# A change to a kernel

A Trainium2 kernel in raw Bass. Each change is traced through the code before it is run; then its result is given, and at the end why.

## The kernel

This version passes the check below. Parts that the changes do not touch are left out, as marked.

~~~python
import math
from contextlib import ExitStack
import concourse.bass as bass
from concourse import mybir
ALU = mybir.AluOpType
ACT = mybir.ActivationFunctionType
AXIS_FREE = mybir.AxisListType.X
F32 = mybir.dt.float32
F16 = mybir.dt.float16
BF16 = mybir.dt.bfloat16
I32 = mybir.dt.int32
I8 = mybir.dt.int8
F8 = mybir.dt.float8e4
REDUCE_MAX = bass.bass_isa.ReduceOp.max
P = 128
F = 256
FC = F // P
H = 4
DH = F // H
DV = DH + 1
PAIRS = H // 2
CHUNK = 256
KT = CHUNK // P
QG = 512
QT = QG // P
CLIP = 10.0
SCALE = float(DH) ** -0.5
RAW_CLIP = CLIP / SCALE
EXP_BIAS = CLIP - 6 * math.log(2.0)
SOURCE_BIAS = 12 * math.log(2.0)
EPS = 1e-5
SLOPE = 0.2
ONE_IN_F8 = 56.0
FACTORS = 4
MINUS_DST = 2
RATIO = 3
DMA = 16
def allocators(nc, ctx, phase):
    def sb(name, shape, dt):
        return ctx.enter_context(nc.sbuf_tensor(f"{phase}_{name}", shape, dt))
    def ps(name, shape, dt):
        return ctx.enter_context(nc.psum_tensor(f"{phase}_{name}", shape, dt))
    def sem(name):
        return ctx.enter_context(nc.semaphore(f"{phase}_{name}"))
    return sb, ps, sem
def hold(engine, semaphore, value, held):
    engine.wait_ge(semaphore, value)
    engine.sem_inc(held, 1)
class Scratch:
    def __init__(self, nc, B, N):
        NT = N // P
        self.q = nc.dram_tensor("q_split", [B, PAIRS, 2, P, N], F16, kind="Internal")
        self.k = nc.dram_tensor("k_split", [B, PAIRS, 2, P, N], F16, kind="Internal")
        self.v = nc.dram_tensor("v_split", [B, H, P, NT * 2 * DV], F16, kind="Internal")
        self.v32 = nc.dram_tensor("v_whole", [B, H, P, NT * DV], F32, kind="Internal")
        self.ctx = nc.dram_tensor("context", [B, N, F], F32, kind="Internal")
        self.x1 = nc.dram_tensor("x_layer1", [B, N, F], F32, kind="Internal")
        self.v1 = nc.dram_tensor("v1_ones", [B, H, P, NT * DV], F32, kind="Internal")
        self.e = nc.dram_tensor("edge_terms", [B, P, NT * 2 * H], F32, kind="Internal")
        self.src = nc.dram_tensor("src_rows", [B * H * NT, P], F32, kind="Internal")
        self.factors = nc.dram_tensor("factors", [B, H, P, FACTORS * NT], F32, kind="Internal")
# ... lines 62 to 76 left out
    def for_layer0(self, nc, ctx, N):
        sb, ps, sem = allocators(nc, ctx, "layer0")
        self.clip_mask = sb("clip_mask", [P, N // P, N], I8)
        self.wqT = sb("wqT", [P, FC, F], F32)
        self.wkT = sb("wkT", [P, FC, F], F32)
        self.wvT = sb("wvT", [P, FC, F], F32)
        self.bq = sb("bq", [P, PAIRS], F32)
        self.bk = sb("bk", [P, PAIRS], F32)
        self.bv = sb("bv", [P, F], F32)
    def for_layer1(self, nc, ctx, N):
        sb, ps, sem = allocators(nc, ctx, "layer1")
        self.no_edge = sb("no_edge", [P, N], I8)
# ... lines 89 to 106 left out
        def _(sp):
            for m, name in enumerate(("Wq", "Wk", "Wv", "Wo")):
                sp.dma_start(raw[:, m], w[name].rearrange("(c p) f -> p c f", p=P)).then_inc(raw_loaded, DMA)
            sp.dma_start(c.w1[:, :, 0:F], w["W"].rearrange("(c p) f -> p c f", p=P)).then_inc(w1_loaded, DMA)
            sp.dma_start(a_rows[:].rearrange("p s d -> p (s d)"), w["a"].partition_broadcast(P)).then_inc(w1_loaded, DMA)
            for dst, name in ((c.bv, "bv"), (c.bo, "bo"), (c.gamma, "gamma"), (c.beta, "beta")):
                sp.dma_start(dst[:], w[name].partition_broadcast(P)).then_inc(rows_loaded, DMA)
            with nc.allow_non_contiguous_dma(reason="two small bias columns"):
                for dst, name in ((c.bq, "bq"), (c.bk, "bk")):
                    sp.dma_start(dst[:], w[name].rearrange("(c p) -> p c", p=P)).then_inc(rows_loaded, DMA)
            hold(sp, rows_loaded, 6 * DMA, sp_held)
# ... lines 118 to 131 left out
        def _(pe):
            pe.wait_ge(raw_loaded, 4 * DMA)
            pe.wait_ge(ident_ready, 1)
            for m in range(4):
                for oc in range(FC):
                    for fc in range(FC):
                        mm = nc.tensor.transpose(turned[m][:, fc, oc * P:(oc + 1) * P],
                                                 raw[:, m, oc, fc * P:(fc + 1) * P], c.ident[:])
                mm.then_inc(turned_ready, 1)
        @block.scalar
        def _(act):
            for m, dst in enumerate((c.wqT, c.wkT, c.wvT, c.woT)):
                act.wait_ge(turned_ready, m + 1)
                nc.scalar.copy(dst[:], turned[m][:]).then_inc(copied, 1)
            act.wait_ge(copied, 4)
# ... lines 147 to 163 left out
def project_layer0(nc, c, s, x, adj, B, N):
    NT = N // P
    STEP = 512
    TT = STEP // P
    ITERATIONS = B * N // (2 * STEP)
    ROWS = NT // ITERATIONS
    assert ROWS * ITERATIONS == NT
    HALF = 8
    HALVES = NT // HALF
    x_steps = x.rearrange("b n f -> (b n) f").rearrange("(i t p) f -> i p t f", p=P, t=TT)
    adj_rows = adj.rearrange("(i p) j -> i p j", p=P)
    STEPS = N // STEP
# ... lines 176 to 214 left out
            def load_x(b, st):
                i = st % 2
                hold(sp, x_turned, STEPS * b + st, sp_held)
                at = x_steps[bass.ds(STEPS * b + st, 1)].rearrange("o p t f -> (o p) t f")
                sp.dma_start(x_in[i][:], at).then_inc(x_loaded[i], DMA)
            def load_adj(row):
                sp.dma_start(adj_in[:], adj_rows[bass.ds(row, 1)].rearrange("o p j -> (o p) j")
                             ).then_inc(adj_loaded, DMA)
# ... lines 223 to 274 left out
            def turn_x(n, i):
                n, i = n + i // 2, i % 2
                pe.wait_ge(x_loaded[i], DMA * (n + 1))
                if not (isinstance(n, int) and n == 0 and i == 0):
                    pe.wait_ge(xT_ready, 2 * n + i)
                for fc in range(FC):
                    for t in range(TT):
                        mm = nc.tensor.transpose(xT_ps[:, fc, t * P:(t + 1) * P],
                                                 x_in[i][:, t, fc * P:(fc + 1) * P], c.ident[:])
                mm.then_inc(x_turned, 1)
            def turn_masks(n, r, half):
                count = HALVES * (ROWS * n + r) + half
                pe.wait_ge(adj_coded, 1 + ROWS * n + r + 1)
                pe.wait_ge(mask_ready, 2 + 2 * count)
                for j in range(HALF):
                    col = (half * HALF + j) * P
                    mm = nc.tensor.transpose(code_ps[half % 2][:, j, :], code[:, col:col + P], c.ident16[:])
                mm.then_inc(mask_turned, 1)
# ... lines 293 to 323 left out
            def copy_x(n, i):
                n, i = n + i // 2, i % 2
                act.wait_ge(x_turned, 1 + 2 * n + i + 1)
                nc.scalar.copy(xT[i][:], xT_ps[:]).then_inc(xT_ready, 1)
# ... lines 328 to 349 left out
            def code_row(row):
                dve.wait_ge(adj_loaded, DMA * (row + 1))
                dve.wait_ge(mask_turned, HALVES * (row + 1))
                nc.vector.tensor_scalar(if_zero[:], adj_in[:], 0.0, -2 * RAW_CLIP, ALU.is_equal, ALU.mult
                                        ).then_inc(zeros_ready, 1)
                dve.wait_ge(zeros_ready, row + 1)
                nc.vector.scalar_tensor_tensor(out=code[:], in0=adj_in[:], scalar=0.0, in1=if_zero[:],
                                               op0=ALU.is_gt, op1=ALU.add).then_inc(adj_coded, 1)
            def keep_masks(row, half):
                dve.wait_ge(mask_turned, HALVES * (row + 1) + half + 1)
                tiles = slice(half * HALF, (half + 1) * HALF)
                nc.vector.tensor_scalar(c.clip_mask[:, tiles, bass.ds(row * P, P)], code_ps[half % 2][:],
                                        0.0, RAW_CLIP, ALU.min, ALU.add).then_inc(mask_ready, 1)
                nc.vector.tensor_scalar(c.edge_bytes[:, tiles, bass.ds(row * P, P)], code_ps[half % 2][:],
                                        0.0, ONE_IN_F8, ALU.is_gt, ALU.mult).then_inc(mask_ready, 1)
# ... lines 365 to 388 left out
def attend_layer0(nc, c, s, B, N):
    NQ, NCH = N // QG, N // CHUNK
    HEAD_UNITS = NQ * NCH
    BODY_UNITS = 2 * HEAD_UNITS
    PAIR_COUNT = B * PAIRS
    UNITS = BODY_UNITS * PAIR_COUNT
    GROUPS = 2 * NQ
    NT = N // P
    S_RING, P_RING, O_RING = 2, 8, 4
    AHEAD = 5
    EXP_AHEAD = 4
    MASK_AHEAD = 2
    assert BODY_UNITS % P_RING == 0 and NCH % O_RING == 0 and AHEAD < P_RING and PAIR_COUNT > 2
    with ExitStack() as ctx:
# ... lines 403 to 433 left out
        LEVELS = NCH.bit_length() - 1
        assert NCH == 1 << LEVELS and LEVELS >= 1
        def unit(u):
            return u // HEAD_UNITS, u % HEAD_UNITS // NCH, u % NCH
        SPLIT_BY = [("DVE", "Pool", "DVE", "Pool", "DVE", "PE", "Pool", "DVE",
                     "DVE", "Pool", "DVE", "Pool", "PE", "DVE", "PE", "DVE")[u % 16] for u in range(BODY_UNITS)]
        def rest_count(it, u):
            mine = [x == SPLIT_BY[u] for x in SPLIT_BY]
            ready = {"DVE": rest_dve, "Pool": rest_pool}[SPLIT_BY[u]]
            return ready, sum(mine) * it + sum(mine[:u + 1])
# ... lines 444 to 465 left out
            def store_group(b, h, g):
                hold(sp, context_ready, NQ * (H * b + h) + g + 1, sp_held)
                dst = s.ctx[bass.ds(b, 1), g * QG:(g + 1) * QG, h * DH:(h + 1) * DH]
                sp.dma_start(dst.rearrange("o (t p) d -> p (o t) d", p=P), context[g % 2][:]
                             ).then_inc(context_stored[g % 2], DMA)
            def batch(b, last):
                for h in range(H):
                    for g in range(NQ):
                        if g == 0 and not (last and h == H - 1):
                            load_head(b, h + 1)
                        store_group(b, h, g)
# ... lines 477 to 540 left out
            def exponentials(it, u):
                if u >= BODY_UNITS:
                    it, u = it + 1, u - BODY_UNITS
                act.wait_ge(masked, BODY_UNITS * it + u + 1)
                nc.scalar.activation(probs[u % P_RING][:], probs[u % P_RING][:], ACT.Exp, bias=c.exp_bias[:],
                                     scale=SCALE).then_inc(probs_ready, 1)
            def copy_sums(it, u):
                g = u // NCH
                if u % NCH == 0:
                    act.wait_ge(group_free, GROUPS * it + g + 1)
                act.wait_ge(probs_free, P_RING + BODY_UNITS * it + u + 1)
                nc.scalar.copy(sums[g % 2][:, u % NCH * QT:(u % NCH + 1) * QT, :], o_ps[u % O_RING][:, :, 0:DV]
                               ).then_inc(sums_free, 1)
# ... lines 554 to 565 left out
        def _(dve):
            LATE = 2
            def mask(it, u):
                if u >= BODY_UNITS:
                    it, u = it + 1, u - BODY_UNITS
                hh, g, j = unit(u)
                dve.wait_ge(scores_ready, BODY_UNITS * it + u + 1)
                dve.wait_ge(probs_free, BODY_UNITS * it + u + 1)
                nc.vector.scalar_tensor_tensor(
                    out=probs[u % P_RING][:], in0=s_ps[u % S_RING][:], scalar=-RAW_CLIP,
                    in1=c.clip_mask[:, KT * j:KT * (j + 1), g * QG:(g + 1) * QG],
                    op0=ALU.max, op1=ALU.min).then_inc(masked, 1)
            def take_rest(it, u):
                if SPLIT_BY[u] != "DVE":
                    return
                dve.wait_ge(probs_ready, BODY_UNITS * it + u + 1)
                p = probs[u % P_RING]
                nc.vector.tensor_tensor(rest[u % P_RING][:], p[:], p[:].bitcast(BF16)[:, :, 1::2], ALU.subtract
                                        ).then_inc(rest_dve, 1)
            def invert(it, g):
                dve.wait_ge(sums_free, O_RING + BODY_UNITS * it + NCH * (g + 1))
                nc.vector.reciprocal(inverse[g % 2][:], sums[g % 2][:, :, DH]).then_inc(inverse_ready, 1)
            def iteration(it, last):
                for u in range(BODY_UNITS):
# ... lines 590 to 593 left out
                    if u % NCH == LATE and g >= 0:
                        invert(it, g)
                    elif u % NCH == LATE and not (isinstance(it, int) and it == 0):
                        invert(it - 1, GROUPS - 1)
                if last:
# ... lines 599 to 606 left out
        def _(pool):
            def take_rest(it, u):
                if SPLIT_BY[u] != "Pool":
                    return
                pool.wait_ge(probs_ready, BODY_UNITS * it + u + 1)
                p = probs[u % P_RING]
                nc.gpsimd.tensor_tensor(rest[u % P_RING][:], p[:], p[:].bitcast(BF16)[:, :, 1::2], ALU.subtract
                                        ).then_inc(rest_pool, 1)
# ... lines 615 to 617 left out
                def scale():
                    pool.wait_ge(inverse_ready, count + 1)
                    if not (isinstance(count, int) and count == 0):
                        pool.wait_ge(context_ready, count)
                    nc.gpsimd.tensor_tensor(scaled[:], sums[i][:, :, 0:DH],
                                            inverse[i][:].unsqueeze(2).to_broadcast([P, NCH * QT, DH]), ALU.mult
                                            ).then_inc(group_free, 1)
# ... lines 625 to 639 left out
            def iteration(it, last):
                for u in range(BODY_UNITS):
                    take_rest(it, u)
                    g, place = u // NCH - 1, u % NCH - FIRST_STEP
                    if place < 0 or place > LEVELS or (g < 0 and isinstance(it, int) and it == 0):
                        continue
                    (group_steps(it, g) if g >= 0 else group_steps(it - 1, GROUPS - 1))[place]()
                if last:
                    for step in group_steps(it, GROUPS - 1):
                        step()
            FIRST_STEP = NCH - LEVELS - 1
# ... lines 651 to 655 left out
def finish_layer0(nc, c, s, x, B, N):
    NT = N // P
    TILES = NT // 2
    CHUNKS = TILES // 2
    V1 = F + 2 * H
    with ExitStack() as ctx:
# ... lines 662 to 701 left out
        STORES = 2
# ... lines 703 to 715 left out
            def store_x1(b, i):
                rows = slice(i * TILES * P, (i + 1) * TILES * P)
                hold(sp, out_ready, 2 * b + i + 1, sp_held)
                at = s.x1[bass.ds(b, 1), rows, :].rearrange("o (t p) f -> p (o t) f", p=P)
                sp.dma_start(at, x_out[i][:]).then_inc(x1_stored[i], DMA)
            def store_v1(b, i):
                hold(sp, v1_ready, 2 + TILES * (2 * b + i + 1), sp_held)
                at = s.v1[bass.ds(b, 1), :, :, i * TILES * DV:(i + 1) * TILES * DV]
                sp.dma_start(at.rearrange("o h p w -> p (o h) w"), v1[i][:].rearrange("p h t d -> p h (t d)")
                             ).then_inc(stored[i], DMA)
                at = s.e[bass.ds(b, 1), :, i * TILES * 2 * H:(i + 1) * TILES * 2 * H]
                sp.dma_start(at.rearrange("o p w -> (o p) w"), edge[i][:].rearrange("p t e -> p (t e)")
                             ).then_inc(stored[i], DMA)
# ... lines 729 to 733 left out
            def batch(b):
                load(b + 1, 0)
                store_x1(b, 0)
                if not isinstance(b, int):
                    store_v1(b - 1, 1)
                load(b + 1, 1)
                store_x1(b, 1)
                store_v1(b, 0)
# ... lines 742 to 758 left out
            def add_bo(b, i):
                b, i = b + i // 2, i % 2
                pool.wait_ge(loaded[i], DMA * (b + 1))
                if not (isinstance(b, int) and b == 0):
                    pool.wait_ge(dve_step, 2 * (2 * b + i) - 2)
                nc.gpsimd.tensor_tensor(x_res[i][:], x_in[i][:],
                                        c.bo[:].unsqueeze(1).to_broadcast([P, TILES, F]), ALU.add
                                        ).then_inc(biased, 1)
            def add_beta(b, i):
                b, i = b + i // 2, i % 2
                pool.wait_ge(x1_stored[i], DMA * (b + 1))
                if not (isinstance(b, int) and b == 0 and i == 0):
                    pool.wait_ge(out_turned, CHUNKS * (2 * b + i))
                nc.gpsimd.tensor_tensor(x_out[i][:], x_in[i][:],
                                        c.beta[:].unsqueeze(1).to_broadcast([P, TILES, F]), ALU.add
                                        ).then_inc(shifted, 1)
            def take_rstd(b, i, norm):
                count = 2 * (2 * b + i) + norm + 1
                pool.wait_ge(moments_ready[norm], 2 * b + i + 1)
                nc.gpsimd.tensor_tensor(var_eps[:, norm], moments[:, norm, :, 1], c.eps[:, 0:TILES], ALU.add
                                        ).then_inc(variance_ready, 1)
                pool.wait_ge(variance_ready, count)
                nc.gpsimd.tensor_tensor(rstd[:, norm], var_eps[:, norm], c.minus_half[:, 0:TILES], ALU.pow
                                        ).then_inc(rstd_ready[norm], 1)
            def half(b, i, bo=True, beta=True):
                take_rstd(b, i, 0)
                if beta:
                    add_beta(b, i + 1)
                take_rstd(b, i, 1)
                if bo:
                    add_bo(b, i + 2)
# ... lines 790 to 802 left out
                def turn(k):
                    if k >= 2:
                        pe.wait_ge(turned_copied, CHUNKS * half + k - 1)
                    for fc in range(FC):
                        for t in range(2):
                            mm = nc.tensor.transpose(turn_ps[k % 2][:, fc, t, :],
                                                     context[i][:, 2 * k + t, fc * P:(fc + 1) * P], c.ident[:])
                    mm.then_inc(turned, 1)
                def project(k):
                    pe.wait_ge(turned_copied, CHUNKS * half + k + 1)
                    if not (isinstance(half, int) and half == 0):
                        pe.wait_ge(added, CHUNKS * (half - 1) + k + 1)
                    for t in range(2):
                        for fc in range(FC):
                            mm = nc.tensor.matmul(o_ps[k][:, t, :], contextT[k % 2][:, fc, t, :],
                                                  c.woT[:, fc, :], start=fc == 0, stop=fc == FC - 1)
                    mm.then_inc(projected, 1)
# ... lines 820 to 855 left out
            def front(b, i):
                half = 2 * b + i
                for k in range(CHUNKS):
                    count = CHUNKS * half + k
                    act.wait_ge(turned, count + 1)
                    if not (isinstance(count, int) and count < 2):
                        act.wait_ge(projected, count - 1)
                    nc.scalar.copy(contextT[k % 2][:], turn_ps[k % 2][:]).then_inc(turned_copied, 1)
            def back(b, i):
                half = 2 * b + i
                for k in range(CHUNKS):
                    act.wait_ge(out_turned, CHUNKS * (half + 1) + k + 1)
                    nc.scalar.copy(outT[i][:, k], turn_ps[k % 2][:]).then_inc(out_copied, 1)
                act.wait_ge(stored[i], STORES * DMA * (b + 1))
                for t in range(TILES):
                    act.wait_ge(v1_projected, TILES * half + t + 1)
                    nc.scalar.copy(edge[i][:, t, :], v1_ps[t % 2][:, F:V1])
                    nc.scalar.copy(v1[i][:, :, t, 0:DH], v1_ps[t % 2][:, 0:F].rearrange("p (h d) -> p h d", h=H)
                                   ).then_inc(v1_ready, 1)
            act.wait_ge(ones_ready, 1)
            act.sem_inc(v1_ready, 2)
            front(0, 0)
            if B > 1:
                with act.Fori(0, B - 1) as b:
                    front(b, 1)
                    back(b, 0)
                    front(b + 1, 0)
                    back(b, 1)
            front(B - 1, 1)
            back(B - 1, 0)
            back(B - 1, 1)
        @block.vector
        def _(dve):
            def take_moments(half, norm, source):
                if norm == 0 and not (isinstance(half, int) and half == 0):
                    dve.wait_ge(moments_ready[1], half)
                for t in range(TILES):
                    last = nc.vector.bn_stats(stats[:, t, :], source[:, t, :])
                last.then_inc(stats_ready, 1)
                hold(dve, stats_ready, 2 * half + 1 + norm, held)
                for t in range(TILES):
                    last = nc.vector.bn_aggr(moments[:, norm, t, :], stats[:, t, :])
                last.then_inc(moments_ready[norm], 1)
            def residual(b, i):
                b, i = b + i // 2, i % 2
                half = 2 * b + i
                X = x_res[i]
                dve.wait_ge(biased, half + 1)
                for k in range(CHUNKS):
                    dve.wait_ge(projected, CHUNKS * half + k + 1)
                    nc.vector.tensor_tensor(X[:, 2 * k:2 * k + 2, :], o_ps[k][:], X[:, 2 * k:2 * k + 2, :],
                                            ALU.add).then_inc(added, 1)
                dve.wait_ge(added, CHUNKS * (half + 1))
                take_moments(half, 0, X)
            def first_norm(b, i):
                half = 2 * b + i
                X, G = x_res[i], x_out[i]
                dve.wait_ge(moments_ready[0], half + 1)
                for t in range(TILES):
                    last = nc.vector.scalar_tensor_tensor(
                        out=X[:, t, :], in0=X[:, t, :], scalar=moments[:, 0, t, 0:1], in1=c.gamma[:],
                        op0=ALU.subtract, op1=ALU.mult)
                last.then_inc(dve_step, 1)
                dve.wait_ge(dve_step, 2 * half + 1)
                dve.wait_ge(rstd_ready[0], half + 1)
                dve.wait_ge(shifted, half + 1)
                for t in range(TILES):
                    last = nc.vector.scalar_tensor_tensor(
                        out=G[:, t, :], in0=X[:, t, :], scalar=rstd[:, 0, t:t + 1], in1=G[:, t, :],
                        op0=ALU.mult, op1=ALU.add)
                last.then_inc(dve_step, 1)
                dve.wait_ge(dve_step, 2 * half + 2)
                take_moments(half, 1, G)
            def second_norm(b, i):
                half = 2 * b + i
                G = x_out[i]
                dve.wait_ge(moments_ready[1], half + 1)
                dve.wait_ge(rstd_ready[1], half + 1)
                for t in range(TILES):
                    last = nc.vector.tensor_scalar(G[:, t, :], G[:, t, :], moments[:, 1, t, 0:1],
                                                   rstd[:, 1, t:t + 1], ALU.subtract, ALU.mult)
                last.then_inc(out_ready, 1)
            residual(0, 0)
            with dve.Fori(0, B - 1) as b:
                for i in range(2):
                    first_norm(b, i)
                    second_norm(b, i)
                    residual(b, i + 1)
            first_norm(B - 1, 0)
            second_norm(B - 1, 0)
            residual(B - 1, 1)
            first_norm(B - 1, 1)
            second_norm(B - 1, 1)
def prepare_layer1(nc, c, s, B, N):
    NT = N // P
    COLS = B * H * NT
    BLOCKS = COLS // P
    MM = 512
    with ExitStack() as ctx:
        sb, ps, sem = allocators(nc, ctx, "prepare1")
        edge = sb("edge_all", [P, B, NT, 2 * H], F32)
        highest = sb("highest", [P, B, H], F32)
        top = sb("top", [P, B, H], F32)
        src = sb("src", [P, B, H, NT], F32)
        d = sb("d", [P, B, H, NT], F32)
        total = sb("s_plus", [P, B, H, NT], F32)
        above = sb("s_above", [P, B, H, NT], F32)
        factors = sb("factors", [P, B, H, FACTORS, NT], F32)
        rows = sb("src_rows_sb", [P, BLOCKS, P], F32)
        ones = sb("ones16", [P, P], BF16)
        rows_ps = ps("rows_ps", [P, BLOCKS, P], F32)
        degree = ps("degree", [P, N], F32)
        loaded = sem("edge_loaded")
        highest_ready = sem("highest_ready")
        top_ready = sem("top_ready")
        src_ready = sem("src_ready")
        dve_step = sem("dve_step")
        exponents_ready = sem("exponents_ready")
        exp_ready = sem("exp_ready")
        negated = sem("negated")
        ones_ready = sem("ones_ready")
        degree_ready = sem("degree_ready")
        rows_ready = sem("rows_ready")
        rows_copied = sem("rows_copied")
        no_edge_ready = sem("no_edge_ready")
        stored = sem("stored")
        sp_held = sem("sp_held")
        block = ctx.enter_context(nc.Block())
        @block.sync
        def _(sp):
            sp.dma_start(edge[:].rearrange("p b t e -> p b (t e)"), s.e[:, :, :].rearrange("b p w -> p b w")
                         ).then_inc(loaded, DMA)
            hold(sp, rows_copied, 1, sp_held)
            width = min(P, COLS)
            sp.dma_start(s.src[:, :].rearrange("(k p) w -> p k w", p=width), rows[0:width]).then_inc(stored, DMA)
            hold(sp, negated, 1, sp_held)
            hold(sp, exp_ready, 3, sp_held)
            for b in range(B):
                sp.dma_start(s.factors[b].rearrange("h p w -> p h w"),
                             factors[:, b].rearrange("p h k t -> p h (k t)")).then_inc(stored, DMA)
            hold(sp, stored, (B + 1) * DMA, sp_held)
        @block.gpsimd
        def _(pool):
            nc.gpsimd.memset(ones[:], 1.0).then_inc(ones_ready, 1)
            pool.wait_ge(highest_ready, 1)
            nc.gpsimd.partition_all_reduce(top[:].rearrange("p b h -> p (b h)"),
                                           highest[:].rearrange("p b h -> p (b h)"), P, REDUCE_MAX
                                           ).then_inc(top_ready, 1)
        @block.tensor
        def _(pe):
            pe.wait_ge(ones_ready, 1)
            for j in range(NT):
                for q in range(N // MM):
                    mm = nc.tensor.matmul(degree[:, q * MM:(q + 1) * MM], ones[:],
                                          c.edge_bytes[:, j, q * MM:(q + 1) * MM].bitcast(F8), start=j == 0, stop=j == NT - 1)
            mm.then_inc(degree_ready, 1)
            pe.wait_ge(src_ready, 1)
            for k in range(BLOCKS):
                mm = nc.tensor.transpose(rows_ps[:, k, :],
                                         src[:].rearrange("p b h t -> p (b h t)")[:, k * P:(k + 1) * P], c.ident[:])
            mm.then_inc(rows_ready, 1)
        @block.scalar
        def _(act):
            act.wait_ge(rows_ready, 1)
            nc.scalar.copy(rows[:], rows_ps[:]).then_inc(rows_copied, 1)
            act.wait_ge(exponents_ready, 1)
            for k, source, scale, bias in ((0, d[:], 1.0, c.source_bias[:]), (1, d[:], SLOPE, c.source_bias[:]),
                                           (RATIO, above[:], SLOPE - 1.0, 0.0)):
                nc.scalar.activation(factors[:, :, :, k, :].rearrange("p b h t -> p (b h) t"),
                                     source.rearrange("p b h t -> p (b h) t"), ACT.Exp, bias=bias, scale=scale
                                     ).then_inc(exp_ready, 1)
        @block.vector
        def _(dve):
            dve.wait_ge(loaded, DMA)
            dst = edge[:, :, :, H:2 * H].rearrange("p b t h -> p b h t")
            for b in range(B):
                last = nc.vector.tensor_reduce(highest[:, b], dst[:, b], AXIS_FREE, ALU.max)
            last.then_inc(highest_ready, 1)
            for b in range(B):
                last = nc.vector.tensor_copy(src[:, b], edge[:, b, :, 0:H].rearrange("p t h -> p h t"))
            last.then_inc(src_ready, 1)
            for b in range(B):
                last = nc.vector.tensor_scalar(factors[:, b, :, MINUS_DST, :], dst[:, b], -1.0, None, ALU.mult)
            last.then_inc(negated, 1)
            dve.wait_ge(top_ready, 1)
            dve.wait_ge(src_ready, 1)
            for b in range(B):
                at = top[:, b].unsqueeze(2).to_broadcast([P, H, NT])
                nc.vector.tensor_tensor(d[:, b], dst[:, b], at, ALU.subtract)
                last = nc.vector.tensor_tensor(total[:, b], src[:, b], at, ALU.add)
            last.then_inc(dve_step, 1)
            dve.wait_ge(dve_step, 1)
            nc.vector.tensor_scalar(above[:], total[:], 0.0, None, ALU.max).then_inc(exponents_ready, 1)
            dve.wait_ge(degree_ready, 1)
            nc.vector.tensor_scalar(c.no_edge[:], degree[:], 0.0, ONE_IN_F8, ALU.is_equal, ALU.mult).then_inc(no_edge_ready, 1)
            dve.wait_ge(no_edge_ready, 1)
def attend_layer1(nc, c, s, out, B, N):
    NT = N // P
    TH = NT // 2
    PAIR = 2
    UNITS = NT // PAIR
    BODY_UNITS = H * UNITS
    S_RING, G_RING = 4, 4
    EVICT_AT = G_RING - 2
    BANK_T = 3
    BANKS = -(-NT // BANK_T)
    PSUM_BANKS = 8
    WORDS = N // 4
    LEVELS = NT.bit_length() - 1
    PREP_STEPS = 5 + LEVELS
    assert BODY_UNITS % S_RING == 0 and BODY_UNITS % G_RING == 0 and H * BANKS % PSUM_BANKS == 0 and B > 2
    with ExitStack() as ctx:
        sb, ps, sem = allocators(nc, ctx, "attend1")
        src_row = [sb(f"src_row{i}", [P, N], F32) for i in range(2)]
        factors = [sb(f"factors{i}", [P, FACTORS, NT], F32) for i in range(H)]
        values = [sb(f"values{i}", [P, NT, DV], F32) for i in range(2)]
        product = sb("product", [P, 2, NT, DV], F32)
        high = [sb(f"high{i}", [P, 2, NT, DV], BF16) for i in range(2)]
        low = [sb(f"low{i}", [P, 2, NT, DV], F16) for i in range(2)]
        total = sb("total", [P, TH, DV], F32)
        total_high = [sb(f"total_high{i}", [P, DV], BF16) for i in range(2)]
        total_low = [sb(f"total_low{i}", [P, DV], F16) for i in range(2)]
        sign = [sb(f"sign{i}", [P, PAIR, N], I8) for i in range(S_RING)]
        positive = [sb(f"positive{i}", [P, PAIR, N], I8) for i in range(G_RING)]
        negative = [sb(f"negative{i}", [P, PAIR, N], I8) for i in range(G_RING)]
        sums = [sb(f"sums{i}", [P, NT, DV], F32) for i in range(2)]
        inverse = sb("inverse", [P, NT], F32)
        hidden = sb("hidden", [P, NT, F], F32)
        x1 = [sb(f"x1_{k}", [P, TH, F], F32) for k in range(2)]
        work = [sb(f"work{k}", [P, TH, F], F32) for k in range(2)]
        stats = [sb(f"stats{k}", [P, TH, 6], F32) for k in range(2)]
        moments = [sb(f"moments{k}", [P, TH, 2], F32) for k in range(2)]
        var_eps = [sb(f"var_eps{k}", [P, TH], F32) for k in range(2)]
        rstd = [sb(f"rstd{k}", [P, TH], F32) for k in range(2)]
        shift = [sb(f"shift{k}", [P, TH], F32) for k in range(2)]
        acc = [ps(f"acc{k}", [P, BANK_T, 2, DV], F32) for k in range(PSUM_BANKS)]
        src_loaded = [sem(f"src_loaded{i}") for i in range(2)]
        head_loaded = [sem(f"head_loaded{i}") for i in range(2)]
        x1_loaded = [sem(f"x1_loaded{k}") for k in range(2)]
        prep_step = sem("prep_step")
        split_ready = sem("split_ready")
        sign_ready = sem("sign_ready")
        positive_ready = sem("positive_ready")
        negative_ready = sem("negative_ready")
        matrices_free = sem("matrices_free")
        bank_summed = sem("bank_summed")
        banks_evicted = sem("banks_evicted")
        negatives_scaled = sem("negatives_scaled")
        inverse_ready = sem("inverse_ready")
        group_ready = sem("group_ready")
        exp_ready = sem("exp_ready")
        x1_added = sem("x1_added")
        mid_ready = sem("mid_ready")
        stats_ready = sem("stats_ready")
        moments_ready = sem("moments_ready")
        variance_ready = sem("variance_ready")
        held = sem("held")
        rstd_ready = sem("rstd_ready")
        shift_ready = sem("shift_ready")
        normed = sem("normed")
        stored = [sem(f"out_stored{k}") for k in range(2)]
        sp_held = sem("sp_held")
        pe_held = sem("pe_held")
        block = ctx.enter_context(nc.Block())
        def bank_tiles(k):
            return slice(k * BANK_T, min((k + 1) * BANK_T, NT))
        def loads_of(b, h):
            return H // 2 * b + h // 2 + 1
        @block.sync
        def _(sp):
            def load_head(b, h):
                head = H * b + h
                bb, hh = (b, h) if h < H else (b + 1, h - H)
                i = hh % 2
                counted = isinstance(head, int)
                if not (counted and head < 2):
                    hold(sp, split_ready, head - 1, sp_held)
                at = s.v1[bass.ds(bb, 1), hh].rearrange("o p w -> (o p) w")
                sp.dma_start(values[i][:].rearrange("p t d -> p (t d)"), at).then_inc(head_loaded[i], DMA)
                if not (counted and head < H):
                    hold(sp, banks_evicted, PSUM_BANKS + BANKS * (head - H + 1), sp_held)
                at = s.factors[bass.ds(bb, 1), hh].rearrange("o p w -> (o p) w")
                sp.dma_start(factors[hh][:].rearrange("p k t -> p (k t)"), at).then_inc(head_loaded[i], DMA)
                if not (counted and head < 2):
                    hold(sp, sign_ready, NT * (head - 1), sp_held)
                at = s.src[bass.ds(head * NT, NT), :].rearrange("t p -> (t p)").partition_broadcast(P)
                sp.dma_start(src_row[i][:], at).then_inc(src_loaded[i], DMA)
            def half_of(t, b, k):
                return t[bass.ds(b, 1), k * TH * P:(k + 1) * TH * P, :].rearrange("o (t p) f -> p (o t) f", p=P)
            def load_x1(b, k):
                if not (isinstance(b, int) and b == 0):
                    hold(sp, normed, 2 * b + k + 1, sp_held)
                sp.dma_start(x1[k][:], half_of(s.x1, b, k)).then_inc(x1_loaded[k], DMA)
            def store_out(b, k):
                hold(sp, normed, 2 + 2 * b + k + 1, sp_held)
                sp.dma_start(half_of(out, b, k), work[k][:]).then_inc(stored[k], DMA)
            def batch(b, first=False, last=False):
                for h in range(H):
                    if not (last and h == H - 1):
                        load_head(b, h + 1)
                    if h == H - 1 and not first:
                        for k in range(2):
                            store_out(b - 1, k)
                            load_x1(b, k)
            for k in range(2):
                sp.sem_inc(stored[k], DMA)
            load_head(0, 0)
            for k in range(2):
                load_x1(0, k)
            batch(0, first=True)
            with sp.Fori(1, B - 1) as b:
                batch(b)
            batch(B - 1, last=True)
            for k in range(2):
                store_out(B - 1, k)
            for k in range(2):
                hold(sp, stored[k], DMA * (B + 1), sp_held)
        @block.gpsimd
        def _(pool):
            def take_rstd(b, k):
                pool.wait_ge(moments_ready, 2 + 2 * b + k + 1)
                nc.gpsimd.tensor_tensor(var_eps[k][:], moments[k][:, :, 1], c.eps[:, 0:TH], ALU.add
                                        ).then_inc(variance_ready, 1)
                pool.wait_ge(variance_ready, 2 * b + k + 1)
                nc.gpsimd.tensor_tensor(rstd[k][:], var_eps[k][:], c.minus_half[:, 0:TH], ALU.pow
                                        ).then_inc(rstd_ready, 1)
            with pool.Fori(0, B) as b:
                for k in range(2):
                    take_rstd(b, k)
        @block.tensor
        def _(pe):
            def unit(b, u):
                h, q = u // UNITS, u % UNITS
                i = h % 2
                if q == 0:
                    hold(pe, split_ready, H * b + h + 1, pe_held)
                hold(pe, negative_ready, BODY_UNITS * b + u + 1, pe_held)
                matrices = (positive[u % G_RING][:].bitcast(F8), negative[u % G_RING][:].bitcast(F8))
                for t in range(NT):
                    bank = BANKS * h + t // BANK_T
                    to = acc[bank % PSUM_BANKS][:, t % BANK_T].rearrange("p s d -> p (s d)")
                    cols = slice(t * P, (t + 1) * P)
                    first = q == 0 and t % BANK_T == 0
                    if first:
                        hold(pe, banks_evicted, H * BANKS * b + bank + 1, pe_held)
                    for j2 in range(PAIR):
                        j = PAIR * q + j2
                        for side in range(2):
                            for part in (high[i], low[i]):
                                mm = nc.tensor.matmul(to[:, side * DV:(side + 1) * DV], matrices[side][:, j2, cols],
                                                      part[:, side, j, :], start=first, stop=False,
                                                      skip_group_check=True)
                                first = False
                    if t == NT - 1:
                        mm.then_inc(matrices_free, 1)
                    if q == UNITS - 1:
                        ends = t == NT - 1 or t % BANK_T == BANK_T - 1
                        for part, totals in enumerate((total_high, total_low)):
                            mm = nc.tensor.matmul(to[:, 0:DV], c.no_edge[:, cols].bitcast(F8), totals[i][:],
                                                  start=False, stop=part == 1 and ends, skip_group_check=True)
                        if ends:
                            mm.then_inc(bank_summed, 1)
            pe.sem_inc(matrices_free, G_RING)
            with pe.Fori(0, B) as b:
                for u in range(BODY_UNITS):
                    unit(b, u)
        EXP_AFTER = (UNITS, UNITS + 2)
        @block.scalar
        def _(act):
            def take_sign(b, u, j2):
                h, q = u // UNITS, u % UNITS
                if q == 0 and j2 == 0:
                    act.wait_ge(src_loaded[h % 2], DMA * loads_of(b, h))
                    act.wait_ge(head_loaded[h % 2], 2 * DMA * loads_of(b, h))
                if j2 == 0 and not (isinstance(b, int) and b == 0 and u < S_RING):
                    act.wait_ge(positive_ready, BODY_UNITS * b + u - S_RING + 1)
                j = PAIR * q + j2
                nc.scalar.activation(sign[u % S_RING][:, j2, :], src_row[h % 2][:], ACT.Sign,
                                     bias=factors[h][:, MINUS_DST, j:j + 1], scale=-1.0).then_inc(sign_ready, 1)
            def exponential(b, k):
                act.wait_ge(group_ready, H * (b + 1))
                act.wait_ge(stored[k], DMA * (b + 1))
                nc.scalar.activation(work[k][:], hidden[:, k * TH:(k + 1) * TH], ACT.Exp).then_inc(exp_ready, 1)
            def norm(b, k, t):
                if t == 0:
                    act.wait_ge(shift_ready, 2 + 2 * b + k + 1)
                mm = nc.scalar.activation(work[k][:, t, :], x1[k][:, t, :], ACT.Identity,
                                          bias=shift[k][:, t:t + 1], scale=rstd[k][:, t:t + 1])
                if t == TH - 1:
                    mm.then_inc(normed, 1)
            def batch(b, first=False):
                for u in range(BODY_UNITS):
                    h, q = u // UNITS, u % UNITS
                    for j2 in range(PAIR):
                        take_sign(b, u, j2)
                        if h == H - 1 and not first:
                            t = PAIR * q + j2
                            norm(b - 1, t // TH, t % TH)
                    if u in EXP_AFTER and not first:
                        exponential(b - 1, EXP_AFTER.index(u))
            batch(0, first=True)
            with act.Fori(1, B) as b:
                batch(b)
            for k in range(2):
                exponential(B - 1, k)
            for k in range(2):
                for t in range(TH):
                    norm(B - 1, k, t)
        @block.vector
        def _(dve):
            def words(t):
                return t.rearrange("p a n -> p (a n)").bitcast(I32)
            def edges(u):
                q = u % UNITS
                return words(c.edge_bytes[:, PAIR * q:PAIR * (q + 1), :])
            def take_positive(b, u):
                dve.wait_ge(sign_ready, PAIR * (BODY_UNITS * b + u + 1))
                dve.wait_ge(matrices_free, BODY_UNITS * b + u + 1)
                nc.vector.tensor_tensor(words(positive[u % G_RING][:]), words(sign[u % S_RING][:]), edges(u),
                                        ALU.bitwise_and).then_inc(positive_ready, 1)
            def take_negative(b, u):
                dve.wait_ge(positive_ready, BODY_UNITS * b + u + 1)
                nc.vector.tensor_tensor(words(negative[u % G_RING][:]), words(positive[u % G_RING][:]), edges(u),
                                        ALU.bitwise_xor).then_inc(negative_ready, 1)
            def multiply(b, h, side):
                head = H * b + h
                i = h % 2
                if side == 0:
                    dve.wait_ge(head_loaded[i], 2 * DMA * loads_of(b, h))
                    if not (isinstance(head, int) and head < 2):
                        dve.wait_ge(matrices_free, G_RING + UNITS * (head - 1))
                factor = factors[h][:, side, :].unsqueeze(2).to_broadcast([P, NT, DV])
                if side == 0 and not (isinstance(head, int) and head == 0):
                    dve.wait_ge(prep_step, PREP_STEPS * (head - 1) + 4)
                nc.vector.tensor_tensor(product[:, side], values[i][:], factor, ALU.mult).then_inc(prep_step, 1)
            def take_high(b, h):
                dve.wait_ge(prep_step, PREP_STEPS * (H * b + h) + 2)
                nc.vector.tensor_copy(high[h % 2][:], product[:]).then_inc(prep_step, 1)
            def take_low(b, h):
                dve.wait_ge(prep_step, PREP_STEPS * (H * b + h) + 3)
                nc.vector.tensor_tensor(low[h % 2][:], product[:], high[h % 2][:], ALU.subtract
                                        ).then_inc(prep_step, 1)
            def add_values(b, h, level):
                width = TH >> level
                if level == 0:
                    pairs = values[h % 2][:, 0:width, :], values[h % 2][:, width:2 * width, :]
                else:
                    dve.wait_ge(prep_step, PREP_STEPS * (H * b + h) + 4 + level)
                    pairs = total[:, 0:width, :], total[:, width:2 * width, :]
                nc.vector.tensor_tensor(total[:, 0:width, :], *pairs, ALU.add).then_inc(prep_step, 1)
            def split_total(b, h, part):
                head = H * b + h
                i = h % 2
                dve.wait_ge(prep_step, PREP_STEPS * head + 4 + LEVELS + part)
                if part == 0:
                    nc.vector.tensor_copy(total_high[i][:], total[:, 0, :]).then_inc(prep_step, 1)
                else:
                    nc.vector.tensor_tensor(total_low[i][:], total[:, 0, :], total_high[i][:], ALU.subtract
                                            ).then_inc(split_ready, 1)
            def scale_bank(b, h, k):
                head = H * b + h
                i = h % 2
                if k == 0 and not (isinstance(head, int) and head < 2):
                    dve.wait_ge(group_ready, head - 1)
                dve.wait_ge(bank_summed, BANKS * head + k + 1)
                tiles = bank_tiles(k)
                count = tiles.stop - tiles.start
                factor = factors[h][:, RATIO, tiles].unsqueeze(2).to_broadcast([P, count, DV])
                nc.vector.tensor_tensor(sums[i][:, tiles], acc[(BANKS * h + k) % PSUM_BANKS][:, 0:count, 1], factor,
                                        ALU.mult).then_inc(negatives_scaled, 1)
            def add_bank(b, h, k):
                i = h % 2
                dve.wait_ge(negatives_scaled, BANKS * (H * b + h) + k + 1)
                tiles = bank_tiles(k)
                nc.vector.tensor_tensor(sums[i][:, tiles],
                                        acc[(BANKS * h + k) % PSUM_BANKS][:, 0:tiles.stop - tiles.start, 0],
                                        sums[i][:, tiles], ALU.add).then_inc(banks_evicted, 1)
            def invert(b, h):
                head = H * b + h
                dve.wait_ge(banks_evicted, PSUM_BANKS + BANKS * (head + 1))
                if not (isinstance(head, int) and head == 0):
                    dve.wait_ge(group_ready, head)
                nc.vector.reciprocal(inverse[:], sums[h % 2][:, :, DH]).then_inc(inverse_ready, 1)
            def divide(b, h):
                if h == 0 and not (isinstance(b, int) and b == 0):
                    dve.wait_ge(mid_ready, 2 * b)
                dve.wait_ge(inverse_ready, H * b + h + 1)
                nc.vector.tensor_tensor(hidden[:, :, h * DH:(h + 1) * DH], sums[h % 2][:, :, 0:DH],
                                        inverse[:].unsqueeze(2).to_broadcast([P, NT, DH]), ALU.mult
                                        ).then_inc(group_ready, 1)
            def add_x1(b, k):
                dve.wait_ge(exp_ready, 2 * b + k + 1)
                dve.wait_ge(x1_loaded[k], DMA * (b + 1))
                nc.vector.scalar_tensor_tensor(out=work[k][:], in0=work[k][:], scalar=1.0, in1=x1[k][:], op0=ALU.min,
                                               op1=ALU.add).then_inc(x1_added, 1)
            def add_positive(b, k):
                dve.wait_ge(x1_added, 2 * b + k + 1)
                part = hidden[:, k * TH:(k + 1) * TH]
                nc.vector.scalar_tensor_tensor(out=x1[k][:], in0=part, scalar=0.0, in1=work[k][:], op0=ALU.max,
                                               op1=ALU.add).then_inc(mid_ready, 1)
            def take_stats(b, k, part):
                if part == 0:
                    dve.wait_ge(mid_ready, 2 * b + k + 1)
                    dve.wait_ge(moments_ready, 2 * b + k + 1)
                for t in range(part * TH // 2, (part + 1) * TH // 2):
                    last = nc.vector.bn_stats(stats[k][:, t, :], x1[k][:, t, :])
                if part == 1:
                    last.then_inc(stats_ready, 1)
            def take_moments(b, k):
                hold(dve, stats_ready, 2 * b + k + 1, held)
                hold(dve, shift_ready, 2 * b + k + 1, held)
                for t in range(TH):
                    last = nc.vector.bn_aggr(moments[k][:, t, :], stats[k][:, t, :])
                last.then_inc(moments_ready, 1)
            def take_shift(b, k):
                dve.wait_ge(rstd_ready, 2 * b + k + 1)
                dve.wait_ge(normed, 2 * b + k + 1)
                nc.vector.scalar_tensor_tensor(out=shift[k][:], in0=moments[k][:, :, 0], scalar=-1.0, in1=rstd[k][:],
                                               op0=ALU.mult, op1=ALU.mult).then_inc(shift_ready, 1)
            def finish_head(b, h, q):
                if q == EVICT_AT:
                    for k in range(BANKS):
                        scale_bank(b, h, k)
                        if k > 0:
                            add_bank(b, h, k - 1)
                    add_bank(b, h, BANKS - 1)
                elif q == EVICT_AT + 1:
                    invert(b, h)
                elif q == EVICT_AT + 2:
                    divide(b, h)
            def prepare_head(b, h, q):
                if q in (1, 2):
                    multiply(b, h, q - 1)
                elif q == EVICT_AT + 1:
                    take_high(b, h)
                elif q == EVICT_AT + 2:
                    take_low(b, h)
                elif q == UNITS - 2:
                    add_values(b, h, 0)
                    add_values(b, h, 1)
                elif q == UNITS - 1:
                    for level in range(2, LEVELS):
                        add_values(b, h, level)
                    for part in range(2):
                        split_total(b, h, part)
            def finish_batch(b, h, q):
                at = UNITS * h + q - UNITS
                if at in (1, 2):
                    (add_x1, add_positive)[at - 1](b, 0)
                elif at == 4:
                    add_x1(b, 1)
                    add_positive(b, 1)
                elif 6 <= at < 10:
                    take_stats(b, (at - 6) // 2, at % 2)
                elif at == 10:
                    for k in range(2):
                        take_moments(b, k)
                elif at == 12:
                    for k in range(2):
                        take_shift(b, k)
            def extras(b, u, first, last):
                h, q = u // UNITS, u % UNITS
                if not first:
                    finish_batch(b - 1, h, q)
                if h > 0:
                    finish_head(b, h - 1, q)
                elif not first:
                    finish_head(b - 1, H - 1, q)
                if h < H - 1:
                    prepare_head(b, h + 1, q)
                elif not last:
                    prepare_head(b + 1, 0, q)
            def batch(b, first=False, last=False):
                for u in range(BODY_UNITS):
                    take_positive(b, u)
                    if u > 0:
                        take_negative(b, u - 1)
                        extras(b, u - 1, first, last)
                take_negative(b, BODY_UNITS - 1)
                extras(b, BODY_UNITS - 1, first, last)
            dve.sem_inc(banks_evicted, PSUM_BANKS)
            for semaphore in (moments_ready, shift_ready, normed):
                dve.sem_inc(semaphore, 2)
            for q in range(UNITS):
                prepare_head(0, 0, q)
            batch(0, first=True)
            with dve.Fori(1, B - 1) as b:
                batch(b)
            batch(B - 1, last=True)
            for q in range(EVICT_AT, UNITS):
                finish_head(B - 1, H - 1, q)
            for k in range(2):
                add_x1(B - 1, k)
                add_positive(B - 1, k)
                for part in range(2):
                    take_stats(B - 1, k, part)
                take_moments(B - 1, k)
                take_shift(B - 1, k)
def program(nc, x, adj, weights, out):
    B, N, _ = x.shape
    s = Scratch(nc, B, N)
    with ExitStack() as ctx:
        c = Constants(nc, ctx, x.shape[1])
        with ExitStack() as layer0:
            c.for_layer0(nc, layer0, N)
            prepare_weights(nc, c, weights)
            project_layer0(nc, c, s, x, adj, B, N)
            attend_layer0(nc, c, s, B, N)
        c.for_layer1(nc, ctx, N)
        finish_layer0(nc, c, s, x, B, N)
        prepare_layer1(nc, c, s, B, N)
        attend_layer1(nc, c, s, out, B, N)
_WEIGHTS = {"Wq": "L0_gnn_Wq", "bq": "L0_gnn_bq", "Wk": "L0_gnn_Wk", "bk": "L0_gnn_bk", "Wv": "L0_gnn_Wv",
            "bv": "L0_gnn_bv", "Wo": "L0_gnn_Wo", "bo": "L0_gnn_bo", "gamma": "L0_gnn_gamma",
            "beta": "L0_gnn_beta", "W": "L1_gnn_W", "a": "L1_gnn_a"}
def kernel(**inputs):
    import numpy as np
    from concourse import bacc
    from concourse.bass_utils import run_bass_kernel_spmd
    nc = bacc.Bacc("TRN2", target_bir_lowering=False, num_devices=1)
    arrays, aps = {}, {}
    for name in ("x", "adj", *_WEIGHTS.values()):
        a = np.ascontiguousarray(inputs[name])
        arrays[f"in_{name}"] = a
        aps[name] = nc.dram_tensor(f"in_{name}", a.shape, mybir.dt.from_np(a.dtype), kind="ExternalInput").ap()
    out = nc.dram_tensor("out", aps["x"].shape, F32, kind="ExternalOutput").ap()
    program(nc, aps["x"], aps["adj"], {short: aps[name] for short, name in _WEIGHTS.items()}, out)
    r = run_bass_kernel_spmd(nc, [arrays], core_ids=[0])
    return r.results[0]["out"]
~~~

## The check

Each version is built for the chip and then run in the instruction-level simulator with its race detector on. The run must end, and the outputs must be finite and agree with the reference within bounds. A version can fail by a data race, a semaphore race, a deadlock, NaN or inf, wrong values, a read of memory that it has not written, or a refusal by the build. The simulator fills memory that was never written with NaN and refuses most reads of bytes that still belong to an earlier tile. The race detector takes semaphore waits and drains, with what follows from them, as order. Queue order serves between TensorE's matmuls and transposes, except in the row-tile case below; on another engine it does not order a compute instruction's write after an earlier compute instruction's read, whatever the distance. It also counts as data races, when nothing orders them, two engines on one PSUM bank and 32-partition quadrant, reads included; two matmuls from different row tiles of one tiling mode into one bank and quadrant; and two Pool instructions in which different Q7 cores both read or both write the same 16 partitions, the cores being counted from each operand's start partition. A wait on an engine's compute instruction covers its earlier compute instructions. Most reads of SBUF or PSUM bytes last written under another tensor's name are refused, padding included.

## Change 1, to the kernel above

~~~diff
--- before.py
+++ after.py
@@ -1056,7 +1056,7 @@
     UNITS = NT // PAIR
     BODY_UNITS = H * UNITS
     S_RING, G_RING = 4, 4
-    EVICT_AT = G_RING - 2
+    EVICT_AT = G_RING - 3
     BANK_T = 3
     BANKS = -(-NT // BANK_T)
     PSUM_BANKS = 8
@@ -1384,11 +1384,11 @@
                 elif q == EVICT_AT + 2:
                     divide(b, h)
             def prepare_head(b, h, q):
-                if q in (1, 2):
-                    multiply(b, h, q - 1)
-                elif q == EVICT_AT + 1:
+                if q in (2, 3):
+                    multiply(b, h, q - 2)
+                elif q == 4:
                     take_high(b, h)
-                elif q == EVICT_AT + 2:
+                elif q == 5:
                     take_low(b, h)
                 elif q == UNITS - 2:
                     add_values(b, h, 0)
~~~

### Trace

1. The diff, in order.
 - Hunk 1: `EVICT_AT` goes from 2 to 1. `finish_head` then evicts at q=1, inverts at q=2 and divides at q=3, touching `acc`, `sums`, `inverse`, `hidden`, `bank_summed`, `banks_evicted`, `inverse_ready`, `group_ready`. The epilogue `range(EVICT_AT, UNITS)` starts at 1.
 - Hunk 2: `multiply` moves to q=2,3, `take_high` to q=4, `take_low` to q=5, touching `product`, `high`, `low`, `prep_step`.

2. Sizes. N is not printed. The constants suit N=2048: NT=16, UNITS=8, BODY_UNITS=32, BANKS=6 (4·6=24 is divisible by 8), LEVELS=4, PREP_STEPS=9. NT=8 would give BANKS=3 and 12 % 8 ≠ 0, which the assert refuses. No shape changes, so no space sum is needed.

3. Does eviction at q=1 ask for a bank sum that PE cannot yet deliver? Take head 1, u=8..15. `extras(b, 9)` runs in the loop trip u=10, after `take_positive(b, 10)` and `take_negative(b, 9)`. `scale_bank(b, 0, 0)` waits for `bank_summed` ≥ 1 (b=0), produced by PE at unit 7. That unit needs `negative_ready` ≥ 8, already issued at trip 8. `take_positive` at trip 10 needs `matrices_free` ≥ 11, which is 4 initial plus units 0..6. PE can stall in unit 8 on `banks_evicted`, but units 0..7 precede that. No cycle is found here; the earlier slot asks one unit fewer.

4. Do the `prep_step` counts still match? Per head: multiply 2, high 1, low 1, four adds at q=6 and q=7, one split part, in total 9. `take_high` waits for +2, `take_low` for +3, `add_values` level 1 for +5. Slots 2,3,4,5,6,7 keep that order, also in the prologue `for q in range(UNITS)`. `multiply` of head 1 waits for 9·0+4, reached by head 0's `take_low` in the prologue. Counts agree.

5. Are `product`, `high` and `low` overwritten too early? `multiply` side 0 for head 2 waits for `matrices_free` ≥ 4+8·1=12, meaning units 0..7 of head 0 are finished, so `high[0]` is free. It runs later than before, so nothing is lost. The new q=2 neighbour `invert` touches `inverse` and `sums`, not `product`.

6. Does `divide` at q=3 meet everything it waits for? `dve.wait_ge(inverse_ready, H * b + h + 1)` follows `invert` at q=2 on the same queue: met. For h=0 and b not the integer 0 there is also `dve.wait_ge(mid_ready, 2 * b)`. The increments of `mid_ready` come only from `add_positive`, on VectorE itself.

7. Where does `add_positive` stand? In `finish_batch`, `at = UNITS * h + q - UNITS`. For h=1, at equals q. At 1: `add_x1(b-1, 0)`; at 2: `add_positive(b-1, 0)`; at 4: `add_x1(b-1, 1)` and `add_positive(b-1, 1)`. `finish_head(b, 0, q)` is called while h=1, so `divide(b, 0)` sits at q=3, that is at=3.

8. With EVICT_AT=2 the divide came at q=4, and `extras` calls `finish_batch` before `finish_head`, so the second `add_positive` was issued just ahead of the wait. Now by hand, b=1: before q=3, `mid_ready` holds 1 (`add_positive(0, 0)`). `divide(1, 0)` waits for 2. The second increment is issued at q=4, behind this wait in the same VectorE stream. The Trainium skill's "PSUM — Partial Sum Buffer" page describes VectorE's queue as strict FIFO, so nothing later can overtake it.

9. Is the wait skipped for some batch? For b=0 the integer test skips it, so batch 0 runs through. The assert `B > 2` makes `dve.Fori(1, B - 1)` run at least once with b=1, and b there is not an integer, so the wait is emitted. No other engine increments `mid_ready`, and its printed initial value is not raised (`moments_ready`, `shift_ready` and `normed` are).

10. Could a race come earlier, in batch 0? `sums` is guarded by `group_ready` ≥ head−1, `inverse` by `group_ready` ≥ head, and `acc` by `bank_summed` and `banks_evicted`. The `factors` reload waits for eviction of head−H. None opens.

11. Weighing: the one fault is a self-wait on every schedule: VectorE at `divide(1, 0)` waits for `mid_ready` ≥ 2 with only 1 reachable. PE, ScalarE and the stores then starve. The forecast is a hang in batch 1, after batch 0's attention loop has run cleanly.

Verdict before the run: it deadlocks (chance of passing: 2 in 100).

### Result

The version deadlocked.

~~~text
DeadlockException: Deadlock detected!
simulate(): machine quiescent with 8 timeline(s) still parked — deadlock:
  Core 0: DVE waits for an instruction of its own.
  The program has branches, so an instruction said to be still to come may never run.
  Core 0: DVE is stuck at I-14779 (EventSemaphore, just before kernel.py:1343): attend1_mid_ready (Sem213) is 1 and must be >= 2. DVE I-14747 (TensorScalarPtr, kernel.py:1354) adds 1 on each pass of its loop, and DVE is stuck in that loop at I-14779; 5 more instructions would add to it.
  Core 0: SP is stuck at I-9140 (EventSemaphore, just before kernel.py:1134): attend1_split_ready (Sem201) is 6 and must be >= 7. DVE I-14668 (TensorTensor, kernel.py:1313) adds 1 on each pass of its loop, and DVE is stuck in that loop at I-14779; 6 more instructions would add to it.
  Core 0: PL is stuck at I-9275 (TensorTensor, kernel.py:1177): attend1_moments_ready (Sem215) is 2 and must be >= 3. DVE I-14953 (BNStatsAggregate, kernel.py:1368) would add 1, but comes 95 instructions after I-14779, where DVE is stuck; 5 more instructions would add to it.
  Core 0: PE is stuck at I-10979 (EventSemaphore, just before kernel.py:1205): attend1_negative_ready (Sem204) is 44 and must be >= 45. DVE I-14493 (TensorTensor, kernel.py:1278) adds 1 on each pass of its loop, and DVE is stuck in that loop at I-14779; 63 more instruction
~~~

## Trying a fix

Step 8 found this: DVE at I-14779 sees `attend1_mid_ready` at 1 and must have 2, while its own later `add_positive` is behind it. The message is cut in the PE line. The second `add_positive` must precede the divide; moving it keeps `EVICT_AT` and all preparation slots.

~~~diff
--- before.py
+++ after.py
@@ -1403,5 +1403,5 @@
                 if at in (1, 2):
                     (add_x1, add_positive)[at - 1](b, 0)
-                elif at == 4:
+                elif at == 3:
                     add_x1(b, 1)
                     add_positive(b, 1)
~~~

At h=1, q=3, `extras` calls `finish_batch` before `finish_head`, so `mid_ready` reaches 2b before `divide(b, 0)`. The new risk is the earlier wait on `exp_ready`: ScalarE issues the second exponential after unit 10, and VectorE asks after `take_positive` of unit 12, which already needs later signs. No counts or tiles change. A race first exposed in later batches remains possible, but the printed waits cover the moved accesses. Chance of passing: 92 in 100.

The patched version passed the check.

The pass confirms that the second `add_positive`, issued at q=3 ahead of `divide`, frees VectorE, and that no fault lay hidden behind it in the checked run; the patched version was not run on a chip. The patch cures the fault and keeps the whole change. It gives up one slot between ScalarE's second `exponential` and the `exp_ready` wait on it. Moving only `divide` back to q=4 is another place to mend, untested.

## Why change 1 failed

The deciding rule comes from the code and the message: an engine cannot wait for its own later instruction. The Trainium skill's PSUM page gives VectorE a strict FIFO queue, so a chip would hang as well; not run. Before the change, `divide` and the second `add_positive` shared slot 4, and `extras` calls `finish_batch` before `finish_head`, so the increment was issued first.

The trace in hindsight. Step 8 decided it, and step 9 closed the way out: no other engine raises the count, and the batch loop emits the wait. Both hold.

The result settles step 2's guess at N: VectorE stopped in `divide(1, 0)`, after the negatives of unit UNITS + 3 of batch 1, so the 44 granted are 4·UNITS + UNITS + 4; UNITS is 8 and BODY_UNITS 32. It also bears out step 11's forecast of a hang in batch 1 with batch 0's attention loop done.

Step 3's finding that the earlier eviction does not block is borne out as well: VectorE passed it in batch 0 and reached q=3 in batch 1, and the patched version, with `EVICT_AT` still at 1, ran to the end. No step rested on left-out lines.

To carry over. When a slot constant moves one engine's waiting step earlier in an unrolled schedule, list where that same engine issues the increments the wait needs, beginning with the first batch that does not skip the wait. Slots written as plain literals, like `at == 4` here, do not move with the constant.
